# A change to a kernel

A Trainium2 kernel in raw Bass. Each change is traced through the code before it is run; then its result is given, and at the end why.

## The inputs

The reference program's inputs, by name, type and shape:

~~~text
x: float32 [6250, 256]
src: int32 [100000]
dst: int32 [100000]
edge_type_8: int32 [100000]
node_type_4: int32 [6250]
L0_gnn_k_linears: float32 [4, 256, 256]
L0_gnn_q_linears: float32 [4, 256, 256]
L0_gnn_v_linears: float32 [4, 256, 256]
L0_gnn_a_linears: float32 [4, 256, 256]
L0_gnn_relation_att: float32 [8, 4, 64, 64]
L0_gnn_relation_msg: float32 [8, 4, 64, 64]
L0_gnn_relation_pri: float32 [8, 4]
L0_gnn_skip: float32 [4]
L0_mix_Wq: float32 [256, 256]
L0_mix_Wk: float32 [256, 256]
L0_mix_Wv: float32 [256, 256]
L0_mix_Wm: float32 [256, 256]
L0_mix_W1: float32 [512, 512]
L0_mix_W2: float32 [512, 256]
L0_mix_g1: float32 [256]
L0_mix_b1: float32 [256]
L0_mix_g2: float32 [256]
L0_mix_b2: float32 [256]
L0_ffn_attention_mask: float32 [8, 1, 1, 512]
L0_ffn_wr: float32 [256, 1]
L0_ffn_br: float32 [1]
L0_ffn_w1: float32 [256, 1024]
L0_ffn_b1: float32 [1024]
L0_ffn_w2: float32 [1024, 256]
L0_ffn_b2: float32 [256]
~~~

## The kernel

This version passes the check below. Parts that the changes do not touch are left out, as marked.

~~~python
import numpy as np
import concourse.bass as bass
from concourse import mybir
f32, i32, i16, bf16 = mybir.dt.float32, mybir.dt.int32, mybir.dt.int16, mybir.dt.bfloat16
ALU = mybir.AluOpType
ACT = mybir.ActivationFunctionType
AX = mybir.AxisListType
P = 128
N, E, C = 6250, 100000, 256
NT = -(-N // P)
NP = NT * P
LAST = N - (NT - 1) * P
GT = 4
NG = -(-NT // GT)
CC = C // P
H, DK = 4, 64
R, T = 8, 4
TABLE_STEPS, MIX_STEPS = 1, 0.7
WINDOW_TILES = 18
NTS = (N + T * (P - 1)) // P
KQV = 3 * C
CH = 256
HALF = CH // P
NCH = E // CH + (1 if E % CH else 0) + NT - 1
CG = -(-NCH // P)
NCP = CG * P
EP, EF = 125, 800
EPAD = E + CH
BIG = 1e30
LN_EPS, ATT_EPS = 1e-5, 1e-6
FF = 4 * C
FC = FF // P
KK = int(0.5 * N) - 1
KT = -(-KK // P)
KLAST = KK - (KT - 1) * P
AW = C + H
def tiles_of(g):
    return list(range(g * GT, min(NT, (g + 1) * GT)))
class Engine:
    def __init__(self, nc, eng, name):
        self.e, self.sem, self.count, self.seen = eng, nc.alloc_semaphore("done_" + name), 0, {}
    def need(self, *tokens):
        for tok in tokens:
            if tok is None:
                continue
            sem, value = tok
            if self.seen.get(id(sem), 0) < value:
                self.e.wait_ge(sem, value)
                self.seen[id(sem)] = value
    def mark(self, ins):
        self.count += 1
        ins.then_inc(self.sem, 1)
        return (self.sem, self.count)
class Slot:
    def __init__(self, nc, name):
        self.sem, self.value, self.last = nc.alloc_semaphore("dma_" + name), 0, None
    def start(self, eng, ins_of, *tokens):
        eng.need(self.last, *tokens)
        self.value += 16
        ins_of().then_inc(self.sem, 16)
        self.last = (self.sem, self.value)
        return self.last
class Banks:
    def __init__(self, banks):
        self.banks, self.free, self.at = banks, [None] * len(banks), -1
    def take(self, pe):
        self.at = (self.at + 1) % len(self.banks)
        pe.need(self.free[self.at])
        return self.at, self.banks[self.at]
def sort_edges(nc, d_dst, d_row, d_sorted, d_place, d_total, room, iota_row, iota_p, pool, unsorted, *ready):
    G = nc.gpsimd
    BLOCKS = -(-E // P)
    NODES = NP + P
    NF = NODES // P
    work, dma = nc.alloc_semaphore("sort_work"), nc.alloc_semaphore("sort_dma")
    lo = 0
    def part(*shape, dt=None):
        nonlocal lo
        n = int(np.prod(shape))
        ap = room[:, lo:lo + n]
        lo += n
        ap = ap if dt is None else ap.bitcast(dt)
        return ap if len(shape) == 1 else ap.rearrange("p (a b) -> p a b", a=shape[0])
    before, same = part(P), part(2, P)
# ... lines 85 to 88 left out
    def step(ins):
        ins.then_inc(work, 1)
        G.wait_ge(work, 1)
        G.sem_clear(work)
    def move(*dmas):
        for i, ins_of in enumerate(dmas):
            ins_of().then_inc(dma, 16)
            G.wait_ge(dma, 16 * (i + 1))
        G.dma_reset(range(dma.num, dma.num + 1))
        G.sem_clear(dma)
    def at_index(i):
        return bass.IndirectOffsetOnAxis(ap=i, axis=0)
# ... lines 101 to 138 left out
        step(G.tensor_tensor(out=moved, in0=moved, in1=a[:, NF - 1:NF], op=ALU.add))
        move(lambda: G.dma_start(d_total[:, :], moved),
             lambda: G.dma_start(other, d_total.rearrange("(o e) u -> o (e u)", o=1).to_broadcast([P, P])))
        step(G.tensor_tensor(out=other, in0=other, in1=before, op=ALU.mult))
# ... lines 143 to 152 left out
def build(nc, x, src, dst, etype, ntype, kW, qW, vW, aW, att, msg, pri, skip, mWq, mWk, mWv, mWm,
# ... lines 154 to 156 left out
    V, A, G, TE = nc.vector, nc.scalar, nc.gpsimd, nc.tensor
    d_dst = nc.dram_tensor("edge_dst", (EPAD, 1), f32)
    d_row = nc.dram_tensor("edge_row", (EPAD, 1), f32)
    d_sorted = [nc.dram_tensor("sorted_" + q, (EPAD, 1), f32) for q in ("dst", "row")]
    d_place = nc.dram_tensor("next_place", (NP + P, 1), f32)
    d_total = nc.dram_tensor("block_total", (P, 1), f32)
    d_rel = nc.dram_tensor("chunk_rel", (NCP, CH), bf16)
    d_off = nc.dram_tensor("chunk_off", (2, NCP), i16)
    d_base = nc.dram_tensor("base", (NP, C), f32)
    d_ktab = nc.dram_tensor("k_table", (NP * R, C), f32)
    d_xn = nc.dram_tensor("xn", (NP, C), f32)
    d_kqv = nc.dram_tensor("kqv", (NP + NTS * P, KQV), f32)
    d_pair = nc.dram_tensor("xl_and_sum", (NP, 2 * C), f32)
    d_pick = nc.dram_tensor("picked", (KT * P + NP, 1), f32)
    d_slot = nc.dram_tensor("node_of_slot", (NTS * P, 1), f32)
    d_vtab = nc.dram_tensor("v_table", (NP * R, C), f32)
    ARENA, E_SIZE = 53200, 5400
    arena = nc.alloc_sbuf_tensor("arena", [P, ARENA], f32)
    at = [0]
    def room(n):
        lo = at[0]
        at[0] += n
        assert at[0] <= ARENA, at[0]
        return lo
    def view(lo, n, pat=None, dt=None, **kw):
        ap = arena[:, lo:lo + n]
        if dt is not None:
            ap = ap.bitcast(dt)
        return ap.rearrange(pat, **kw) if pat else ap
# ... lines 186 to 203 left out
    B_SIZE = ARENA - lo_B
    banks = [nc.alloc_psum_tensor(f"bank{i}", [P, 512], f32) for i in range(8)]
# ... lines 206 to 212 left out
    def transpose(dst_ps, src_ap):
        return TE.transpose(dst_ps, src_ap, ident)
    def rsqrt(eng_vars, y, tmp, n, tok):
        dve.need(tok)
        t = dve.mark(V.tensor_scalar(y.bitcast(i32), eng_vars.bitcast(i32), -0.5, float(0x5F3759DF), ALU.mult, ALU.add))
        for _ in range(3):
            dve.need(t)
            t = dve.mark(V.tensor_tensor(out=tmp, in0=y, in1=y, op=ALU.mult))
            dve.need(t)
            t = dve.mark(V.scalar_tensor_tensor(out=tmp, in0=tmp, scalar=-0.5, in1=eng_vars, op0=ALU.mult, op1=ALU.mult))
            dve.need(t)
            t = dve.mark(V.scalar_tensor_tensor(out=y, in0=tmp, scalar=1.5, in1=y, op0=ALU.add, op1=ALU.mult))
        return t
    sm = [small]
    def tiny(n, dt=None):
        lo = sm[0]
        sm[0] += n
        assert sm[0] <= small + 1000
        ap = arena[:, lo:lo + n]
        return ap if dt is None else ap.bitcast(dt)
    stats = tiny(GT * 6).rearrange("p (t s) -> p t s", s=6)
    mv = tiny(GT * 2).rearrange("p (t s) -> p t s", s=2)
    var, rstd, nt_tmp, shift = tiny(GT), tiny(GT), tiny(GT), tiny(GT)
    g1T, b1T = tiny(CC), tiny(CC)
    att_eps = tiny(1)
    priP = tiny(CC * R).rearrange("p (c r) -> p c r", c=CC)
    fb1T = tiny(FC)
    skn, skip_part = tiny(NT), tiny(NT)
    skipP = tiny(T)
    brP = tiny(1)
    wrT = tiny(CC)
    def ln_stats(tile_aps, tok):
        n = len(tile_aps)
        dve.need(tok)
        ts = []
        for i, ap in enumerate(tile_aps):
            ts.append(dve.mark(V.bn_stats(stats[:, i, :], ap)))
        for i in range(n):
            dve.need(ts[i])
            t = dve.mark(V.bn_aggr(mv[:, i, :], stats[:, i, :]))
        dve.need(t)
        t = dve.mark(V.tensor_scalar(var[:, 0:n], mv[:, 0:n, 1], LN_EPS, None, ALU.add))
        return rsqrt(var[:, 0:n], rstd[:, 0:n], nt_tmp[:, 0:n], n, t)
    s_small = [Slot(nc, f"small{i}") for i in range(8)]
    nsm = [0]
    def load_small(dst_ap, src_ap, *tok):
        nsm[0] += 1
        return s_small[nsm[0] % 8].start(sp, lambda: nc.sync.dma_start(dst_ap, src_ap, allow_slow_non_contiguous=True), *tok)
    lo = lo_B
    W = [view(lo + c * T * KQV, T * KQV) for c in range(CC)]; lo += CC * T * KQV
    BD = view(lo, CC * R * P, "p (c r n) -> p c r n", c=CC, r=R); lo += CC * R * P
    NGX, NKQV = 4, 3
# ... lines 265 to 268 left out
    lo = lo_B
    tabs = [view(lo + i * R * C, R * C, "p (r n) -> p r n", r=R) for i in range(2)]; lo += 2 * R * C
    NZ = 3
# ... lines 272 to 274 left out
    lo = lo_S
# ... lines 276 to 278 left out
    is_t, before, colsum, colend = (view(lo + i * T * NT, T * NT, "p (t j) -> p t j", t=T) for i in range(4)); lo += 4 * T * NT
# ... lines 280 to 290 left out
    lo = lo_E
    NX = 3
    xs = [view(lo + i * GT * C, GT * C, "p (t n) -> p t n", t=GT) for i in range(NX)]; lo += NX * GT * C
    xns = [view(lo + i * GT * C, GT * C, "p (t n) -> p t n", t=GT) for i in range(2)]; lo += 2 * GT * C
    b2row = view(lo, C); lo += C
    assert lo <= lo_E + E_SIZE
    sx = [Slot(nc, f"x{i}") for i in range(NX)]
    sbase = [Slot(nc, f"base{i}") for i in range(2)]
    t_zero = dve.mark(V.memset(xs[(NG - 1) % NX][:, :, :], 0.0))
    dve.need(t_zero)
    t = dve.mark(V.memset(ntN_i, T))
    t_n = [load_small(ntN_i[0:NT - 1, :], ntype[0:(NT - 1) * P].rearrange("(j p) -> j p", p=P), t),
           load_small(ntN_i[NT - 1:NT, 0:LAST], ntype[(NT - 1) * P:N].rearrange("(o p) -> o p", o=1), t)]
    t_b2 = load_small(b2row, b2.rearrange("(o n) -> o n", o=1).to_broadcast([P, C]))
    x_free = [None] * NX
    x_free[(NG - 1) % NX] = t_zero
    def load_x(g):
        i = g % NX
        ts = tiles_of(g)
        if g < NG - 1:
            return sx[i].start(sp, lambda: nc.sync.dma_start(
                xs[i][:, 0:len(ts), :], x[g * 512:g * 512 + len(ts) * P, :].rearrange("(t p) n -> p t n", p=P)), x_free[i])
        return sx[i].start(sp, lambda: nc.sync.dma_start(xs[i][0:LAST, 0, :], x[g * 512:N, :]), x_free[i])
    tx = [None] * NG
    for g in range(NX):
        tx[g] = load_x(g) if not (g == (NG - 1) % NX) else sx[g].start(sp, lambda: nc.sync.dma_start(
# ... lines 317 to 329 left out
    k, bank = allb.take(pe)
    tp = pe.mark(TE.transpose(bank[:, 0:NT], ntN, ident[0:NT, 0:NT]))
    dve.need(tp)
    allb.free[k] = t = dve.mark(V.tensor_copy(ntP, bank[:, 0:NT]))
    dve.need(t)
    for ty in range(T):
        t = dve.mark(V.tensor_scalar(is_t[:, ty, :], ntP, float(ty), None, ALU.is_equal))
    pe.need(t)
    k, bank = allb.take(pe)
    TE.matmul(bank[:, 0:T * NT], lhsT=tri, rhs=is_t, start=True, stop=True)
    k2, bank2 = allb.take(pe)
    tp = pe.mark(TE.matmul(bank2[:, 0:T * NT], lhsT=ones, rhs=is_t, start=True, stop=True))
    dve.need(tp)
    t = dve.mark(V.tensor_copy(before, bank[:, 0:T * NT].rearrange("p (t j) -> p t j", t=T)))
    t2 = allb.free[k] = allb.free[k2] = dve.mark(V.tensor_copy(colsum, bank2[:, 0:T * NT].rearrange("p (t j) -> p t j", t=T)))
    dve.need(t2)
    for ty in range(T):
# ... lines 347 to 358 left out
    t2 = dve.mark(V.tensor_tensor(out=colend, in0=colend, in1=colsum, op=ALU.subtract))
    dve.need(t, t2)
    t = dve.mark(V.tensor_scalar(t_first, t_first, float(P), None, ALU.mult))
    t2 = dve.mark(V.tensor_tensor(out=colend, in0=colend, in1=before, op=ALU.add))
# ... lines 363 to 372 left out
    for ty in range(1, T - 1):
        t2 = dve.mark(V.tensor_scalar(w_cmp, iota_row[:, 0:NTS], t_end[:, ty:ty + 1], None, ALU.is_ge))
# ... lines 375 to 388 left out
    for ty in range(1, T):
# ... lines 390 to 394 left out
    def place_nodes(j):
        rows = P if j < NT - 1 else LAST
        s_slot[j % 4].start(pool, lambda: G.indirect_dma_start(
            d_slot[:, :], bass.IndirectOffsetOnAxis(ap=slot_i[0:rows, j:j + 1], axis=0), node_f[0:rows, j:j + 1], None),
            t_slot, t_nf, t_pad)
    xn_free = [None, None]
    s_xn = [Slot(nc, f"xn{i}") for i in range(2)]
    pe_read = [None, None]
    t_xT = [None] * NG
    for g in range(NG):
        ts = tiles_of(g)
        n = len(ts)
        xb, xnb = xs[g % NX], xns[g % 2]
        if g == NG - 1:
            dve.need(x_free[g % NX])
            tz = dve.mark(V.memset(xb[:, 0, :], 0.0))
            x_free[g % NX] = tz
            tx[g] = load_x(g)
        t = ln_stats([xb[:, i, :] for i in range(n)], tx[g])
        dve.need(t, xn_free[g % 2], pe_read[g % 2], s_xn[g % 2].last)
        for i in range(n):
            t = dve.mark(V.tensor_scalar(xnb[:, i, :], xb[:, i, :], mv[:, i, 0:1], rstd[:, i:i + 1], ALU.subtract, ALU.mult))
        pe.need(t, t_id)
        for c in range(CC):
            k, bank = allb.take(pe)
            for i in range(n):
                ins = transpose(bank[:, i * P:(i + 1) * P], xnb[:, i, c * P:(c + 1) * P])
            tp = pe.mark(ins)
            act.need(tp)
            t_xT[g] = allb.free[k] = act.mark(A.copy(xT[:, c, g * 512:g * 512 + n * P], bank[:, 0:n * P]))
        pe_read[g % 2] = tp
        s_xn[g % 2].start(sp, lambda: nc.sync.dma_start(
            d_xn[g * 512:g * 512 + n * P, :].rearrange("(t p) n -> p t n", p=P), xnb[:, 0:n, :]), t)
        for j in ts:
            place_nodes(j)
        pool.need(t, t_b2)
        tb = pool.mark(G.tensor_tensor(out=xb[:, 0:n, :], in0=xb[:, 0:n, :], in1=xnb[:, 0:n, :], op=ALU.add))
        xn_free[g % 2] = tb
        pool.need(tb)
        tb = pool.mark(G.tensor_tensor(out=xb[:, 0:n, :], in0=xb[:, 0:n, :],
                                       in1=b2row.unsqueeze(1).to_broadcast([P, n, C]), op=ALU.add))
        x_free[g % NX] = sbase[g % 2].start(sp, lambda: nc.sync.dma_start(
            d_base[g * 512:g * 512 + n * P, :].rearrange("(t p) n -> p t n", p=P), xb[:, 0:n, :]), tb)
        if g + NX < NG - 1:
            tx[g + NX] = load_x(g + NX)
    t_base_all = [s.last for s in sbase]
    t_xn_all = [s.last for s in s_xn]
    E_free = [xn_free[0], xn_free[1], tp] + t_base_all + t_xn_all
    def load_blocks(rel, *tok):
        dve.need(*tok)
        tz = dve.mark(V.memset(BD[:, :, :, :], 0.0))
        toks = []
        for c in range(CC):
            for h2 in range(2):
                toks.append(load_small(BD[h2 * DK:(h2 + 1) * DK, c, :, h2 * DK:(h2 + 1) * DK],
                                       rel[:, 2 * c + h2, :, :].rearrange("r d e -> d r e"), tz))
        return toks
# ... lines 452 to 471 left out
    k, bank = allb.take(pe)
    tp = pe.mark(TE.transpose(bank[:, 0:NTS], slotN, ident[0:NTS, 0:NTS]))
# ... lines 474 to 481 left out
    def at_nodes(nodes, s):
        return bass.IndirectOffsetOnAxis(ap=nodes[:, s:s + 1], axis=0)
    def gather_x(s):
        s_xg[s % NGX].start(pool, lambda: G.indirect_dma_start(xg[s % NGX], None, d_xn[:, :], at_nodes(from_i, s)),
                            t_from, xg_free[s % NGX], *t_xn_all)
    def turn_x(s):
        pe.need(s_xg[s % NGX].last)
        k, bank = allb.take(pe)
        for c in range(CC):
            ins = transpose(bank[:, c * P:(c + 1) * P], xg[s % NGX][:, c * P:(c + 1) * P])
        tp = xg_free[s % NGX] = pe.mark(ins)
        act.need(tp, xgT_free[s % 2])
        t_xgT[s] = allb.free[k] = act.mark(A.copy(xgT[s % 2], bank[:, 0:C].rearrange("p (c n) -> p c n", c=CC)))
# ... lines 495 to 526 left out
        def fetch(j):
            s_zin[j % NZ].start(sp, lambda: nc.sync.dma_start(zin[j % NZ], d_kqv[j * P:(j + 1) * P, col:col + C]),
                                zin_free[j % NZ], *w_free, *t_kqv_all)
        def turn(j):
            pe.need(s_zin[j % NZ].last)
            k, bank = bk.take(pe)
            for c in range(CC):
                ins = transpose(bank[:, c * P:(c + 1) * P], zin[j % NZ][:, c * P:(c + 1) * P])
            tp = zin_free[j % NZ] = pe.mark(ins)
            act.need(tp, zT_free[j % 2], *w_free)
            t_zT[j] = bk.free[k] = act.mark(A.copy(zT[j % 2], bank[:, 0:C].rearrange("p (c n) -> p c n", c=CC)))
# ... lines 538 to 567 left out
    lo = lo_E
# ... lines 569 to 595 left out
    t2 = dve.mark(V.memset(padv[:, 2:4], 0.0))
# ... lines 597 to 602 left out
    NB = NT
# ... lines 604 to 607 left out
    k, bank = allb.take(pe)
    tp = pe.mark(TE.matmul(bank[:, 0:NB + 1], lhsT=ones[0:EP, :], rhs=cnt, start=True, stop=True))
# ... lines 610 to 652 left out
    lo = lo_E
# ... lines 654 to 680 left out
    NQ = 4
# ... lines 682 to 689 left out
    for _ in range(WINDOW_TILES):
# ... lines 691 to 700 left out
    CR = [view(b_ + i * NCP, NCP)[0:H, :] for b_ in (lo_S + 3072, lo) for i in range(2)]
    lo += 2 * NCP
    assert lo <= lo_E + E_SIZE
    def to_rows(dst_row, src_pg, *tok):
        pe.need(*tok)
        k, bank = allb.take(pe)
        for g in range(CG):
            ins = transpose(bank[0:H, g * P:(g + 1) * P], src_pg(g))
        tp = pe.mark(ins)
        dve.need(tp)
        allb.free[k] = dve.mark(V.tensor_copy(dst_row, bank[0:H, :]))
        return allb.free[k]
# ... lines 713 to 729 left out
    for r_ in (brkA, brkB, eqp, eqn):
# ... lines 731 to 734 left out
    for _ in k_table:
        pass
    k_done = list(tab_last)
    def background():
        tb_ = load_blocks(msg, *k_done)
        yield
        yield from make_table(bg, d_vtab, 2 * C, tb_, True)
        v_done.extend(tab_last)
        yield from mix()
    v_done = []
    mix_done = []
    def elu1(o, ps, tmp, tok, free):
        act.need(tok, free)
        act.mark(A.activation(tmp, ps, ACT.Exp))
        t = act.mark(A.activation(o, ps, ACT.Relu))
        dve.need(t)
        return t, dve.mark(V.scalar_tensor_tensor(out=o, in0=tmp, scalar=1.0, in1=o, op0=ALU.min, op1=ALU.add))
    def normalise(o, tiles_, tok, free):
        n = len(tiles_)
        dve.need(tok)
# ... lines 755 to 768 left out
        for i, (k, bank, j) in enumerate(tiles_):
            t = bg.free[k] = act.mark(A.activation(o[:, i, :], bank[:, j * C:(j + 1) * C], ACT.Identity,
                                                   bias=shift[:, i:i + 1], scale=rstd[:, i:i + 1]))
        normed[0] = t
        yield
    normed = [None]
    def mix():
        HM = 32
        lo = lo_B
        WKV = view(lo, CC * 2 * C, "p (c n) -> p c n", c=CC); lo += CC * 2 * C
        WQ = view(lo, CC * C, "p (c n) -> p c n", c=CC); lo += CC * C
        WM = view(lo, CC * C, "p (c n) -> p c n", c=CC); lo += CC * C
        W1 = view(lo, 4 * 512, "p (c n) -> p c n", c=4); lo += 4 * 512
        W2 = view(lo, 4 * C, "p (c n) -> p c n", c=4); lo += 4 * C
        g2row = view(lo, C); lo += C
        QT = view(lo, CC * 512, "p (c n) -> p c n", c=CC); lo += CC * 512
        HC = P // HM
        KVX = view(lo, CC * (P + HC), "p (c n) -> p c n", c=CC); lo += CC * (P + HC)
        zn = view(lo, GT * CC * HC, "p (t c h) -> p t c h", t=GT, c=CC); lo += GT * CC * HC
        bmask = view(lo, P); lo += P
        mT = view(lo, CC * 512, "p (c n) -> p c n", c=CC); lo += CC * 512
        lo_h = lo
        hT = view(lo, 4 * 512, "p (c n) -> p c n", c=4); lo += 4 * 512
        base = view(lo, GT * C, "p (t n) -> p t n", t=GT); lo += GT * C
        xh = view(lo, GT * C, "p (t n) -> p t n", t=GT); lo += GT * C
        assert lo <= lo_B + B_SIZE, (lo - lo_B, B_SIZE)
        Kb = [view(lo_h + i * C, C) for i in range(2)]
        Tb = [view(lo_h + 2 * C + i * C, C) for i in range(2)]
        VX = P + 1
        Vb = [view(lo_h + 4 * C + i * CC * VX, CC * VX, "p (c n) -> p c n", c=CC) for i in range(2)]
        tw_ = [load_small(WKV[:, :, 0:C], mWk.rearrange("(c p) n -> p c n", p=P), *v_done),
               load_small(WKV[:, :, C:2 * C], mWv.rearrange("(c p) n -> p c n", p=P), *v_done),
               load_small(WQ, mWq.rearrange("(c p) n -> p c n", p=P), *v_done),
               load_small(WM, mWm.rearrange("(c p) n -> p c n", p=P), *v_done),
               load_small(W1, mW1.rearrange("(c p) n -> p c n", p=P), *v_done),
               load_small(W2, mW2.rearrange("(c p) n -> p c n", p=P), *v_done),
               load_small(g2row, g2.rearrange("(o n) -> o n", o=1).to_broadcast([P, C]), *v_done),
               load_small(g1T, g1.rearrange("(c p) -> p c", p=P)),
               load_small(b1T, b1.rearrange("(c p) -> p c", p=P))]
        dve.need(*v_done)
        for i in range(2):
            for c in range(CC):
                t = dve.mark(V.memset(Vb[i][:, c, P:VX], 1.0))
        t_ae = dve.mark(V.memset(att_eps, ATT_EPS))
        act.need(t_ae)
        t = dve.mark(V.memset(bmask, 0.0))
        dve.need(t)
        for b in range(P // HM):
            t_bm = dve.mark(V.memset(bmask[b * HM:(b + 1) * HM, b * HM:(b + 1) * HM], 1.0))
        yield
        k_free = [t_bm, t_bm]
        pe.need(*tw_)
        for tile in range(NT):
            rows = P if tile < NT - 1 else LAST
            i = tile % 2
            k, bank = bg.take(pe)
            for c in range(CC):
# ... lines 826 to 845 left out
        for g in range(NG):
# ... lines 847 to 923 left out
            for i0 in range(0, n, 2):
                k, bank = bg.take(pe)
                for i4 in range(i0, min(n, i0 + 2)):
                    for kc in range(4):
                        ins = TE.matmul(bank[:, (i4 - i0) * C:(i4 - i0 + 1) * C], lhsT=hT[:, kc, i4 * P:(i4 + 1) * P], rhs=W2[:, kc, :],
                                        start=kc == 0, stop=kc == 3)
                tp = pe.mark(ins)
                kb += [(k, bank, j) for j in range(min(n, i0 + 2) - i0)]
                yield
            h_free = tp
            yield from normalise(xh, kb, tp, x_free_)
            dve.need(normed[0], tb_, *tw_)
            t = dve.mark(V.tensor_tensor(out=xh[:, 0:n, :], in0=xh[:, 0:n, :], in1=g2row.unsqueeze(1).to_broadcast([P, n, C]), op=ALU.mult))
            yield
            dve.need(t)
            t = dve.mark(V.tensor_tensor(out=base[:, 0:n, :], in0=base[:, 0:n, :], in1=xh[:, 0:n, :], op=ALU.add))
            x_free_ = t
            base_free = s_bw.start(sp, lambda: nc.sync.dma_start(rows_d, base[:, 0:n, :]), t)
            yield
        mix_done.extend([base_free, h_free, x_free_, mT_free, th, tmt])
    lo = lo_E
    NR = 5
    ring = [view(lo + i * HALF * C, HALF * C, "p (j n) -> p j n", j=HALF) for i in range(NR)]; lo += NR * HALF * C
    lo_E2 = lo
    RB = 4
# ... lines 949 to 957 left out
    def gather(i, table):
        g, c = divmod(i, P)
        s = i % NR
        toks = []
        for j in range(HALF):
            toks.append(s_ring[s][j].start(pool, lambda: G.indirect_dma_start(
                ring[s][:, j, :], None, table[:, :], bass.IndirectOffsetOnAxis(ap=idxE[:, g, j, c:c + 1], axis=0)),
                t_edge, t_cr, ring_free[s], *tabtok))
        got[i] = toks
    work = background()
    credit = [0.0]
    def advance(steps):
        credit[0] += steps
        while credit[0] >= 1:
            credit[0] -= 1
            next(work, None)
    tabtok[:] = k_done
    LOOK = NR - 1
    relB_free = [None, None]
    t_relB = [None, None]
    def load_relB(kb):
        s = kb % 2
        n = min(RB, NCH - kb * RB)
        t_relB[s] = s_relB[s].start(sp, lambda: nc.sync.dma_start(
            relB[s][:, 0:n, :], d_rel[kb * RB:kb * RB + n, :].rearrange("(o k) e -> o (k e)", o=1).to_broadcast([P, n * CH])),
            t_rel, t_edge, t_cr, relB_free[s])
# ... lines 984 to 990 left out
    def offsets(i, row, eng, limit):
        if i % 8 == 0:
            n = min(8, NCP - i)
            _, vals = nc.values_load_multi_w_load_instructions(
                offr[0:1, row * NCP + i:row * NCP + i + n], engines=[eng], min_val=0, max_val=limit,
                skip_runtime_bounds_check_because="a chunk's tile is at most the number of tiles")
            reg_batch[eng] = vals
        return reg_batch[eng][i % 8]
    def make_oh(i):
        s, b = i % 3, (i // RB) % 2
        dve.need(t_relB[b], oh_free[s])
        t_oh[i] = dve.mark(V.tensor_scalar(oh[s], relB[b][:, i % RB, :], iota_p, None, ALU.is_equal))
        if i % RB == RB - 1 or i == NCH - 1:
            relB_free[b] = t_oh[i]
            if (i // RB + 2) * RB < NCH:
                load_relB(i // RB + 2)
# ... lines 1007 to 1014 left out
        k, bank = fg.take(pe)
# ... lines 1016 to 1037 left out
    lo = lo_E2
    F = [view(lo + i * CH, CH) for i in range(4)]; lo += 4 * CH
    LM = view(lo, CG * H, "p (g h) -> p g h", g=CG); lo += CG * H
    FM = view(lo, CG * H, "p (g h) -> p g h", g=CG); lo += CG * H
# ... lines 1042 to 1067 left out
    allb.free = list(fg.free[0:2])
    t1 = to_rows(rLM, lambda g: LM[:, g, :], t)
    t2 = to_rows(rFM, lambda g: FM[:, g, :], t)
# ... lines 1071 to 1079 left out
    for o, r_ in ((cF, rCF), (cB, rCB)):
        k, bank = allb.take(pe)
        for g in range(CG):
            ins = TE.transpose(bank[:, g * H:(g + 1) * H], r_[:, g * P:(g + 1) * P], ident[0:H, 0:H])
        tp = pe.mark(ins)
# ... lines 1085 to 1107 left out
    lo = lo_E2
# ... lines 1109 to 1116 left out
    def finish_chunk(i, k, bank, tp):
        nonlocal t_acc
        off = offsets(i, 1, mybir.EngineType.DVE, NT * AW)
        dve.need(tp, t_acc)
        t_acc = fg.free[k] = dve.mark(V.tensor_tensor(out=acc[:, bass.ds(off, AW)], in0=acc[:, bass.ds(off, AW)], in1=bank[:, 0:AW], op=ALU.add))
# ... lines 1122 to 1144 left out
        k, bank = fg.take(pe)
# ... lines 1146 to 1153 left out
    for _ in work:
        pass
    ALLB = Banks(banks)
    ALLB.free = [t_acc] * 8
    t_a = t_in[NCH - 1][1]
    done = [t_acc, tp, t_a] + mix_done
    pe.need(*done)
    lo = lo_B
    Wa = view(lo, T * CC * C, "p (t c n) -> p t c n", t=T, c=CC); lo += T * CC * C
# ... lines 1163 to 1167 left out
    lo = lo_S
    wS, wsel, slot, slot_i = view(lo, NT), view(lo + NT, NT), view(lo + 2 * NT, NT), view(lo + 3 * NT, NT, dt=i32); lo += 4 * NT
    key, khi, klo, eqm, cum, colt, selv, lower = (view(lo + i * NT, NT) for i in range(8)); lo += 8 * NT
    RADIX = 16
# ... lines 1172 to 1177 left out
    lo = 0
    NX1 = 3
    ag = [view(lo + i * GT * C, GT * C, "p (t n) -> p t n", t=GT) for i in range(2)]; lo += 2 * GT * C
    x1 = [view(lo + i * GT * C, GT * C, "p (t n) -> p t n", t=GT) for i in range(NX1)]; lo += NX1 * GT * C
    pair = [view(lo + i * GT * 2 * C, GT * 2 * C, "p (t n) -> p t n", t=GT) for i in range(2)]; lo += 2 * GT * 2 * C
    MA = [view(lo + i * CC * T * P, CC * T * P, "p (t c n) -> p t c n", t=T, c=CC) for i in range(2)]; lo += 2 * CC * T * P
    aT = [view(lo + i * C, C, "p (c n) -> p c n", c=CC) for i in range(2)]; lo += 2 * C
    rden = view(lo, GT * H, "p (t h) -> p t h", t=GT); lo += GT * H
    assert lo <= CC * NP
    lo = lo_E
    ntr2 = [view(lo + i * 512, 512, dt=i32) for i in range(2)]; lo += 1024
    xlT = view(lo, CC * 512, "p (c n) -> p c n", c=CC); lo += CC * 512
    assert lo <= lo_E + E_SIZE
    s_b2 = [Slot(nc, f"x1in{i}") for i in range(NX1)]
    s_nt2 = [Slot(nc, f"nt2_{i}") for i in range(2)]
    s_pair, s_out = [Slot(nc, f"pair{i}") for i in range(2)], [Slot(nc, f"out{i}") for i in range(2)]
    x1_free, nt_free = [None] * NX1, [None] * 2
    ag_free, ma_free = [None] * 2, [None] * 2
    accv = acc.rearrange("p (t n) -> p t n", n=AW)
    def rows_of(d, g):
        return d[g * 512:g * 512 + len(tiles_of(g)) * P, :].rearrange("(t p) n -> p t n", p=P)
    def load_group(g):
        n, s = len(tiles_of(g)), g % 2
        valid = min(N - g * 512, n * P)
        s_b2[g % NX1].start(sp, lambda: nc.sync.dma_start(x1[g % NX1][:, 0:n, :], rows_of(d_base, g)), x1_free[g % NX1], *done)
        s_nt2[s].start(sp, lambda: nc.sync.dma_start(
            ntr2[s][:, 0:valid], ntype[g * 512:g * 512 + valid].rearrange("(o n) -> o n", o=1).to_broadcast([P, valid])), nt_free[s], *done)
        if valid < n * P:
            dve.need(nt_free[s], *done)
            tm = dve.mark(V.memset(ntr2[s][:, valid:n * P], 0))
            dve.need(tm)
    ta_ = [load_small(Wa[:, t, :, :], aW[t].rearrange("(c p) n -> p c n", p=P), *done) for t in range(T)]
    load_group(0)
    load_group(1)
    t_wr = [load_small(brP, br.rearrange("(o n) -> o n", o=1).to_broadcast([P, 1])),
            load_small(wrT, wr.rearrange("(c p) o -> p (c o)", p=P))]
    tf_ = [load_small(F1, fw1.rearrange("(c p) n -> p c n", p=P), *done),
           load_small(F2, fw2.rearrange("(c p) n -> p c n", p=P), *done),
           load_small(fb2row, fb2.rearrange("(o n) -> o n", o=1).to_broadcast([P, C]), *done),
           load_small(fb1T, fb1.rearrange("(c p) -> p c", p=P))]
    dve.need(*done)
    act.need(*done)
    def average(g):
        ts = tiles_of(g)
        n = len(ts)
        t = dve.mark(V.tensor_scalar(rden[:, 0:n, :], accv[:, ts[0]:ts[0] + n, C:AW], 0.5, None, ALU.max))
        dve.need(t)
        t = dve.mark(V.reciprocal(rden[:, 0:n, :], rden[:, 0:n, :]))
        dve.need(t, ag_free[g % 2])
        for i4 in range(n):
            t = dve.mark(V.tensor_tensor(out=ag[g % 2][:, i4, :].rearrange("p (h d) -> p h d", h=H),
                                         in0=accv[:, ts[i4], 0:C].rearrange("p (h d) -> p h d", h=H),
                                         in1=rden[:, i4, :].unsqueeze(2).to_broadcast([P, H, DK]), op=ALU.mult))
        return t
    t_ag, t_ma, t_x1, t_wS = {}, {}, {}, [None]
    def split_types(tile):
        g, i4 = divmod(tile, GT)
        s = tile % 2
        pe.need(t_ag[g])
        k, bank = ALLB.take(pe)
        for c in range(CC):
            ins = transpose(bank[:, c * P:(c + 1) * P], ag[g % 2][:, i4, c * P:(c + 1) * P])
        ag_free[g % 2] = tp = pe.mark(ins)
        act.need(tp, ma_free[s])
        ta2 = ALLB.free[k] = act.mark(A.copy(aT[s], bank[:, 0:C].rearrange("p (c n) -> p c n", c=CC)))
        dve.need(ta2, s_nt2[g % 2].last, ma_free[s])
        for ty in range(T):
            tm = dve.mark(V.scalar_tensor_tensor(
                out=MA[s][:, ty, :, :], in0=ntr2[g % 2][:, i4 * P:(i4 + 1) * P].unsqueeze(1).to_broadcast([P, CC, P]), scalar=float(ty),
                in1=aT[s], op0=ALU.is_equal, op1=ALU.mult))
        nt_free[g % 2] = t_ma[tile] = tm
    def finish_group(g):
        ts = tiles_of(g)
        n, s = len(ts), g % 2
        xb = x1[g % NX1]
        t = ln_stats([xb[:, i, :] for i in range(n)], t_x1[g])
        dve.need(t)
        t = dve.mark(V.scalar_tensor_tensor(out=shift[:, 0:n], in0=mv[:, 0:n, 0], scalar=-1.0, in1=rstd[:, 0:n], op0=ALU.mult, op1=ALU.mult))
        act.need(t, s_pair[s].last)
        for i4 in range(n):
            t_xl = act.mark(A.activation(pair[s][:, i4, 0:C], xb[:, i4, :], ACT.Identity, bias=shift[:, i4:i4 + 1], scale=rstd[:, i4:i4 + 1]))
        pool.need(t_xl, s_out[s].last, s_pair[s].last)
        t = pool.mark(G.tensor_tensor(out=pair[s][:, 0:n, C:2 * C], in0=xb[:, 0:n, :], in1=pair[s][:, 0:n, 0:C], op=ALU.add))
        x1_free[g % NX1] = t
        s_pair[s].start(sp, lambda: nc.sync.dma_start(rows_of(d_pair, g), pair[s][:, 0:n, :]), t, t_xl)
        if g < NG - 1:
            s_out[s].start(sp, lambda: nc.sync.dma_start(rows_of(out, g), pair[s][:, 0:n, C:2 * C]), t)
        else:
            s_out[s].start(sp, lambda: nc.sync.dma_start(out[g * 512:N, :], pair[s][0:LAST, 0, C:2 * C]), t)
        yield
        t_xlT = turn_rows(pair[s], n, t_xl)
        yield
        t_wS[0] = router_weight(wS[:, ts[0]:ts[0] + n], n, t_xlT)
        yield
    xlT_free = [None]
    def turn_rows(src_, n, *tok):
        pe.need(*tok)
        for c in range(CC):
            k, bank = ALLB.take(pe)
            for i4 in range(n):
                ins = transpose(bank[:, i4 * P:(i4 + 1) * P], src_[:, i4, c * P:(c + 1) * P])
            tp = pe.mark(ins)
            act.need(tp, xlT_free[0])
            tt = ALLB.free[k] = act.mark(A.copy(xlT[:, c, 0:n * P], bank[:, 0:n * P]))
        return tt
    def router_weight(o, n, tok):
        pe.need(tok, *t_wr)
        k, bank = ALLB.take(pe)
        for i4 in range(n):
            for c in range(CC):
                ins = TE.matmul(bank[:, i4:i4 + 1], lhsT=xlT[:, c, i4 * P:(i4 + 1) * P], rhs=wrT[:, c:c + 1], start=c == 0, stop=c == CC - 1)
        xlT_free[0] = tp = pe.mark(ins)
        dve.need(tp, *t_wr)
        t = ALLB.free[k] = dve.mark(V.tensor_scalar(o, bank[:, 0:n], brP, None, ALU.add))
        return t
    t_ag[0] = average(0)
    split_types(0)
    pe.need(*ta_)
    finishing = iter(())
    for g in range(NG):
        ts = tiles_of(g)
        n = len(ts)
        for i4 in range(n):
            tile = ts[i4]
            if i4 == n - 1 and g + 1 < NG:
                t_ag[g + 1] = average(g + 1)
            if tile + 1 < NT:
                split_types(tile + 1)
            pe.need(t_ma[tile])
            k, bank = ALLB.take(pe)
            for i in range(T * CC):
                ty, c = divmod(i, CC)
                ins = TE.matmul(bank[:, 0:C], lhsT=MA[tile % 2][:, ty, c, :], rhs=Wa[:, ty, c, :], start=i == 0, stop=i == T * CC - 1)
            ma_free[tile % 2] = tp = pe.mark(ins)
            next(finishing, None)
            dve.need(tp, s_b2[g % NX1].last, t_skn)
            t_x1[g] = ALLB.free[k] = dve.mark(V.scalar_tensor_tensor(
                out=x1[g % NX1][:, i4, :], in0=bank[:, 0:C], scalar=skn[:, tile:tile + 1], in1=x1[g % NX1][:, i4, :], op0=ALU.mult, op1=ALU.add))
        for _ in finishing:
            pass
        finishing = finish_group(g)
        if g + 2 < NG:
            load_group(g + 2)
    for _ in finishing:
# ... lines 1322 to 1329 left out
    t2 = dve.mark(V.tensor_scalar(lo_i, ki, 65535, None, ALU.bitwise_and))
    dve.need(t, t2)
    t = dve.mark(V.tensor_copy(khi, hi_i))
    t2 = dve.mark(V.tensor_copy(klo, lo_i))
# ... lines 1334 to 1337 left out
    for q in (khi, klo):
# ... lines 1339 to 1341 left out
        dve.need(t)
    def total(cols, tok):
        pe.need(tok)
        k, bank = ALLB.take(pe)
        tp = pe.mark(TE.matmul(bank[:, 0:cols.shape[1]], lhsT=ones, rhs=cols, start=True, stop=True))
        dve.need(tp)
        return k, bank
    def largest(src_, tok):
        dve.need(tok)
        t = dve.mark(V.memset(thr, 0.0))
# ... lines 1352 to 1367 left out
    t_tri = dve.mark(V.tensor_scalar(tri, iota_row, iota_p, None, ALU.is_gt))
    def count_before(o, mask, tok):
        pe.need(tok, t_tri)
        k, bank = ALLB.take(pe)
        TE.matmul(bank[:, 0:NT], lhsT=tri, rhs=mask, start=True, stop=True)
        tp = pe.mark(TE.matmul(bank[:, 64:64 + NT], lhsT=ones, rhs=mask, start=True, stop=True))
        dve.need(tp)
        t = dve.mark(V.tensor_copy(colt, bank[:, 64:64 + NT]))
        t2 = dve.mark(V.memset(o[:, 0:1], 0.0))
# ... lines 1377 to 1386 left out
    t2 = dve.mark(V.tensor_scalar(cum, khi, thr, 65537.0, ALU.is_gt, ALU.mult))
# ... lines 1388 to 1397 left out
    k, bank = total(cntp[:, 0:1], t)
# ... lines 1399 to 1422 left out
    k, bank = ALLB.take(pe)
    tp = pe.mark(TE.transpose(bank[:, 0:KT], pickN, ident[0:KT, 0:KT]))
    act.need(tp)
    t_picked = ALLB.free[k] = act.mark(A.copy(picked, bank[:, 0:KT]))
    KG = -(-KT // GT)
    lo = 0
    pk = [view(lo + i * GT * 2 * C, GT * 2 * C, "p (t n) -> p t n", t=GT) for i in range(2)]; lo += 2 * GT * 2 * C
    NY = 3
    yb = [view(lo + i * C, C) for i in range(NY)]; lo += NY * C
    s_pk = [[Slot(nc, f"pk{i}_{j}") for j in range(GT)] for i in range(2)]
    s_y = [Slot(nc, f"y{i}") for i in range(NY)]
    stage6 = [q.last for q in s_pair + s_out]
    pk_free, h_free = [t_slot, t_slot], None
    def picked_of(g):
        return list(range(g * GT, min(KT, (g + 1) * GT)))
    def gather_picked(g):
        for i, j in enumerate(picked_of(g)):
            s_pk[g % 2][i].start(pool, lambda: G.indirect_dma_start(
                pk[g % 2][:, i, :], None, d_pair[:, :], bass.IndirectOffsetOnAxis(ap=picked[:, j:j + 1], axis=0)),
                t_picked, pk_free[g % 2], *stage6)
# ... lines 1443 to 1445 left out
    dve.need(*tf_)
    t_xlT = turn_rows(pk[0], len(picked_of(0)), *[q.last for q in s_pk[0]])
    for g in range(KG):
        js = picked_of(g)
        n, s = len(js), g % 2
        w = n * P
        if g + 1 < KG:
            gather_picked(g + 1)
        t_w = router_weight(wsel[:, g * GT:g * GT + n], n, t_xlT)
        for oc in range(FC):
            k, bank = ALLB.take(pe)
            for c in range(CC):
                ins = TE.matmul(bank[:, 0:w], lhsT=F1[:, c, oc * P:(oc + 1) * P], rhs=xlT[:, c, 0:w], start=c == 0, stop=c == CC - 1)
            tp = pe.mark(ins)
            act.need(tp, h_free)
            th = ALLB.free[k] = act.mark(A.activation(hF[:, oc, 0:w], bank[:, 0:w], ACT.Gelu_apprx_tanh, bias=fb1T[:, oc:oc + 1]))
        xlT_free[0] = tp
        if g + 1 < KG:
            t_xlT = turn_rows(pk[1 - s], len(picked_of(g + 1)), *[q.last for q in s_pk[1 - s]])
        pe.need(th)
        for i, j in enumerate(js):
# ... lines 1467 to 1480 left out
_INS = ["x", "src", "dst", "edge_type_8", "node_type_4", "L0_gnn_k_linears", "L0_gnn_q_linears", "L0_gnn_v_linears",
# ... lines 1482 to 1484 left out
def kernel(**inputs):
# ... lines 1486 to 1490 left out
    for name in _INS:
        a = _np.ascontiguousarray(inputs[name])
        arrays["in_" + name] = a
        args.append(nc.dram_tensor("in_" + name, a.shape, mybir.dt.from_np(a.dtype), kind="ExternalInput").ap())
    o = nc.dram_tensor("out_x", (N, C), f32, kind="ExternalOutput").ap()
# ... lines 1496 to 1499 left out
~~~

## The check

Each version is built for the chip and then run in the instruction-level simulator with its race detector on. The run must end, and the outputs must be finite and agree with the reference within bounds. A version can fail by a data race, a semaphore race, a deadlock, NaN or inf, wrong values, a read of memory that it has not written, or a refusal by the build. The simulator fills memory that was never written with NaN and refuses most reads of bytes that still belong to an earlier tile. The race detector takes semaphore waits and drains, with what follows from them, as order. Queue order serves between TensorE's matmuls and transposes, except in the row-tile case below; on another engine it does not order a compute instruction's write after an earlier compute instruction's read, whatever the distance. It also counts as data races, when nothing orders them, two engines on one PSUM bank and 32-partition quadrant, reads included; two matmuls from different row tiles of one tiling mode into one bank and quadrant; and two Pool instructions in which different Q7 cores both read or both write the same 16 partitions, the cores being counted from each operand's start partition. A wait on an engine's compute instruction covers its earlier compute instructions. Most reads of SBUF or PSUM bytes last written under another tensor's name are refused, padding included.

## Change 1, to the kernel above

~~~diff
--- before.py
+++ after.py
@@ -15,7 +15,7 @@
 CC = C // P
 H, DK = 4, 64
 R, T = 8, 4
-TABLE_STEPS, MIX_STEPS = 1, 0.7
+TABLE_STEPS, MIX_STEPS = 1, 0.55
 WINDOW_TILES = 18
 NTS = (N + T * (P - 1)) // P
 KQV = 3 * C
@@ -234,13 +234,11 @@
     mv = tiny(GT * 2).rearrange("p (t s) -> p t s", s=2)
     var, rstd, nt_tmp, shift = tiny(GT), tiny(GT), tiny(GT), tiny(GT)
     g1T, b1T = tiny(CC), tiny(CC)
-    att_eps = tiny(1)
     priP = tiny(CC * R).rearrange("p (c r) -> p c r", c=CC)
     fb1T = tiny(FC)
     skn, skip_part = tiny(NT), tiny(NT)
     skipP = tiny(T)
     brP = tiny(1)
-    wrT = tiny(CC)
     def ln_stats(tile_aps, tok):
         n = len(tile_aps)
         dve.need(tok)
@@ -292,7 +290,6 @@
     NX = 3
     xs = [view(lo + i * GT * C, GT * C, "p (t n) -> p t n", t=GT) for i in range(NX)]; lo += NX * GT * C
     xns = [view(lo + i * GT * C, GT * C, "p (t n) -> p t n", t=GT) for i in range(2)]; lo += 2 * GT * C
-    b2row = view(lo, C); lo += C
     assert lo <= lo_E + E_SIZE
     sx = [Slot(nc, f"x{i}") for i in range(NX)]
     sbase = [Slot(nc, f"base{i}") for i in range(2)]
@@ -301,7 +298,7 @@
     t = dve.mark(V.memset(ntN_i, T))
     t_n = [load_small(ntN_i[0:NT - 1, :], ntype[0:(NT - 1) * P].rearrange("(j p) -> j p", p=P), t),
            load_small(ntN_i[NT - 1:NT, 0:LAST], ntype[(NT - 1) * P:N].rearrange("(o p) -> o p", o=1), t)]
-    t_b2 = load_small(b2row, b2.rearrange("(o n) -> o n", o=1).to_broadcast([P, C]))
+    shifts, s_sh = [tiny(2 * GT) for _ in range(2)], [None] * 2
     x_free = [None] * NX
     x_free[(NG - 1) % NX] = t_zero
     def load_x(g):
@@ -411,9 +408,13 @@
             x_free[g % NX] = tz
             tx[g] = load_x(g)
         t = ln_stats([xb[:, i, :] for i in range(n)], tx[g])
-        dve.need(t, xn_free[g % 2], pe_read[g % 2], s_xn[g % 2].last)
+        dve.need(t, s_sh[g % 2])
+        sh = shifts[g % 2]
+        t = dve.mark(V.scalar_tensor_tensor(out=sh[:, 0:n], in0=mv[:, 0:n, 0], scalar=-1.0, in1=rstd[:, 0:n], op0=ALU.mult, op1=ALU.mult))
+        t2 = dve.mark(V.tensor_copy(sh[:, GT:GT + n], rstd[:, 0:n]))
+        act.need(t, t2, xn_free[g % 2], pe_read[g % 2], s_xn[g % 2].last)
         for i in range(n):
-            t = dve.mark(V.tensor_scalar(xnb[:, i, :], xb[:, i, :], mv[:, i, 0:1], rstd[:, i:i + 1], ALU.subtract, ALU.mult))
+            t = s_sh[g % 2] = act.mark(A.activation(xnb[:, i, :], xb[:, i, :], ACT.Identity, bias=sh[:, i:i + 1], scale=sh[:, GT + i:GT + i + 1]))
         pe.need(t, t_id)
         for c in range(CC):
             k, bank = allb.take(pe)
@@ -427,12 +428,8 @@
             d_xn[g * 512:g * 512 + n * P, :].rearrange("(t p) n -> p t n", p=P), xnb[:, 0:n, :]), t)
         for j in ts:
             place_nodes(j)
-        pool.need(t, t_b2)
-        tb = pool.mark(G.tensor_tensor(out=xb[:, 0:n, :], in0=xb[:, 0:n, :], in1=xnb[:, 0:n, :], op=ALU.add))
-        xn_free[g % 2] = tb
-        pool.need(tb)
-        tb = pool.mark(G.tensor_tensor(out=xb[:, 0:n, :], in0=xb[:, 0:n, :],
-                                       in1=b2row.unsqueeze(1).to_broadcast([P, n, C]), op=ALU.add))
+        pool.need(t)
+        xn_free[g % 2] = tb = pool.mark(G.tensor_tensor(out=xb[:, 0:n, :], in0=xb[:, 0:n, :], in1=xnb[:, 0:n, :], op=ALU.add))
         x_free[g % NX] = sbase[g % 2].start(sp, lambda: nc.sync.dma_start(
             d_base[g * 512:g * 512 + n * P, :].rearrange("(t p) n -> p t n", p=P), xb[:, 0:n, :]), tb)
         if g + NX < NG - 1:
@@ -780,7 +777,7 @@
         WM = view(lo, CC * C, "p (c n) -> p c n", c=CC); lo += CC * C
         W1 = view(lo, 4 * 512, "p (c n) -> p c n", c=4); lo += 4 * 512
         W2 = view(lo, 4 * C, "p (c n) -> p c n", c=4); lo += 4 * C
-        g2row = view(lo, C); lo += C
+        g2row, b2row = view(lo, C), view(lo + C, C); lo += 2 * C
         QT = view(lo, CC * 512, "p (c n) -> p c n", c=CC); lo += CC * 512
         HC = P // HM
         KVX = view(lo, CC * (P + HC), "p (c n) -> p c n", c=CC); lo += CC * (P + HC)
@@ -803,14 +800,13 @@
                load_small(W1, mW1.rearrange("(c p) n -> p c n", p=P), *v_done),
                load_small(W2, mW2.rearrange("(c p) n -> p c n", p=P), *v_done),
                load_small(g2row, g2.rearrange("(o n) -> o n", o=1).to_broadcast([P, C]), *v_done),
+               load_small(b2row, b2.rearrange("(o n) -> o n", o=1).to_broadcast([P, C]), *v_done),
                load_small(g1T, g1.rearrange("(c p) -> p c", p=P)),
                load_small(b1T, b1.rearrange("(c p) -> p c", p=P))]
         dve.need(*v_done)
         for i in range(2):
             for c in range(CC):
                 t = dve.mark(V.memset(Vb[i][:, c, P:VX], 1.0))
-        t_ae = dve.mark(V.memset(att_eps, ATT_EPS))
-        act.need(t_ae)
         t = dve.mark(V.memset(bmask, 0.0))
         dve.need(t)
         for b in range(P // HM):
@@ -936,6 +932,9 @@
             t = dve.mark(V.tensor_tensor(out=xh[:, 0:n, :], in0=xh[:, 0:n, :], in1=g2row.unsqueeze(1).to_broadcast([P, n, C]), op=ALU.mult))
             yield
             dve.need(t)
+            t = dve.mark(V.tensor_tensor(out=xh[:, 0:n, :], in0=xh[:, 0:n, :], in1=b2row.unsqueeze(1).to_broadcast([P, n, C]), op=ALU.add))
+            yield
+            dve.need(t)
             t = dve.mark(V.tensor_tensor(out=base[:, 0:n, :], in0=base[:, 0:n, :], in1=xh[:, 0:n, :], op=ALU.add))
             x_free_ = t
             base_free = s_bw.start(sp, lambda: nc.sync.dma_start(rows_d, base[:, 0:n, :]), t)
@@ -1180,19 +1179,21 @@
     ag = [view(lo + i * GT * C, GT * C, "p (t n) -> p t n", t=GT) for i in range(2)]; lo += 2 * GT * C
     x1 = [view(lo + i * GT * C, GT * C, "p (t n) -> p t n", t=GT) for i in range(NX1)]; lo += NX1 * GT * C
     pair = [view(lo + i * GT * 2 * C, GT * 2 * C, "p (t n) -> p t n", t=GT) for i in range(2)]; lo += 2 * GT * 2 * C
-    MA = [view(lo + i * CC * T * P, CC * T * P, "p (t c n) -> p t c n", t=T, c=CC) for i in range(2)]; lo += 2 * CC * T * P
-    aT = [view(lo + i * C, C, "p (c n) -> p c n", c=CC) for i in range(2)]; lo += 2 * C
+    NMA = 3
+    MA = [view(lo + i * CC * T * P, CC * T * P, "p (t c n) -> p t c n", t=T, c=CC) for i in range(NMA)]; lo += NMA * CC * T * P
     rden = view(lo, GT * H, "p (t h) -> p t h", t=GT); lo += GT * H
     assert lo <= CC * NP
     lo = lo_E
     ntr2 = [view(lo + i * 512, 512, dt=i32) for i in range(2)]; lo += 1024
     xlT = view(lo, CC * 512, "p (c n) -> p c n", c=CC); lo += CC * 512
+    aT = [view(lo + i * C, C, "p (c n) -> p c n", c=CC) for i in range(NMA)]; lo += NMA * C
+    wrrow, wr_prod = view(lo, C), view(lo + C, C); lo += 2 * C
     assert lo <= lo_E + E_SIZE
     s_b2 = [Slot(nc, f"x1in{i}") for i in range(NX1)]
     s_nt2 = [Slot(nc, f"nt2_{i}") for i in range(2)]
     s_pair, s_out = [Slot(nc, f"pair{i}") for i in range(2)], [Slot(nc, f"out{i}") for i in range(2)]
     x1_free, nt_free = [None] * NX1, [None] * 2
-    ag_free, ma_free = [None] * 2, [None] * 2
+    ag_free, ma_free = [None] * 2, [None] * NMA
     accv = acc.rearrange("p (t n) -> p t n", n=AW)
     def rows_of(d, g):
         return d[g * 512:g * 512 + len(tiles_of(g)) * P, :].rearrange("(t p) n -> p t n", p=P)
@@ -1210,7 +1211,7 @@
     load_group(0)
     load_group(1)
     t_wr = [load_small(brP, br.rearrange("(o n) -> o n", o=1).to_broadcast([P, 1])),
-            load_small(wrT, wr.rearrange("(c p) o -> p (c o)", p=P))]
+            load_small(wrrow, wr.rearrange("n o -> o n").to_broadcast([P, C]), *done)]
     tf_ = [load_small(F1, fw1.rearrange("(c p) n -> p c n", p=P), *done),
            load_small(F2, fw2.rearrange("(c p) n -> p c n", p=P), *done),
            load_small(fb2row, fb2.rearrange("(o n) -> o n", o=1).to_broadcast([P, C]), *done),
@@ -1229,10 +1230,10 @@
                                          in0=accv[:, ts[i4], 0:C].rearrange("p (h d) -> p h d", h=H),
                                          in1=rden[:, i4, :].unsqueeze(2).to_broadcast([P, H, DK]), op=ALU.mult))
         return t
-    t_ag, t_ma, t_x1, t_wS = {}, {}, {}, [None]
+    t_ag, t_ma, t_x1, t_wS, pair_read = {}, {}, {}, [None], [None] * 2
     def split_types(tile):
         g, i4 = divmod(tile, GT)
-        s = tile % 2
+        s = tile % NMA
         pe.need(t_ag[g])
         k, bank = ALLB.take(pe)
         for c in range(CC):
@@ -1250,10 +1251,19 @@
         ts = tiles_of(g)
         n, s = len(ts), g % 2
         xb = x1[g % NX1]
-        t = ln_stats([xb[:, i, :] for i in range(n)], t_x1[g])
+        dve.need(t_x1[g])
+        for i in range(n):
+            t = dve.mark(V.bn_stats(stats[:, i, :], xb[:, i, :]))
+        dve.need(t)
+        for i in range(n):
+            t = dve.mark(V.bn_aggr(mv[:, i, :], stats[:, i, :]))
+        dve.need(t)
+        t = dve.mark(V.tensor_scalar(var[:, 0:n], mv[:, 0:n, 1], LN_EPS, None, ALU.add))
+        yield
+        t = rsqrt(var[:, 0:n], rstd[:, 0:n], nt_tmp[:, 0:n], n, t)
         dve.need(t)
         t = dve.mark(V.scalar_tensor_tensor(out=shift[:, 0:n], in0=mv[:, 0:n, 0], scalar=-1.0, in1=rstd[:, 0:n], op0=ALU.mult, op1=ALU.mult))
-        act.need(t, s_pair[s].last)
+        act.need(t, s_pair[s].last, pair_read[s])
         for i4 in range(n):
             t_xl = act.mark(A.activation(pair[s][:, i4, 0:C], xb[:, i4, :], ACT.Identity, bias=shift[:, i4:i4 + 1], scale=rstd[:, i4:i4 + 1]))
         pool.need(t_xl, s_out[s].last, s_pair[s].last)
@@ -1265,9 +1275,8 @@
         else:
             s_out[s].start(sp, lambda: nc.sync.dma_start(out[g * 512:N, :], pair[s][0:LAST, 0, C:2 * C]), t)
         yield
-        t_xlT = turn_rows(pair[s], n, t_xl)
-        yield
-        t_wS[0] = router_weight(wS[:, ts[0]:ts[0] + n], n, t_xlT)
+        t_wS[0] = router_weight(wS[:, ts[0]:ts[0] + n], [pair[s][:, i4, 0:C] for i4 in range(n)], t_xl)
+        pair_read[s] = t_wS[0]
         yield
     xlT_free = [None]
     def turn_rows(src_, n, *tok):
@@ -1280,35 +1289,29 @@
             act.need(tp, xlT_free[0])
             tt = ALLB.free[k] = act.mark(A.copy(xlT[:, c, 0:n * P], bank[:, 0:n * P]))
         return tt
-    def router_weight(o, n, tok):
-        pe.need(tok, *t_wr)
-        k, bank = ALLB.take(pe)
-        for i4 in range(n):
-            for c in range(CC):
-                ins = TE.matmul(bank[:, i4:i4 + 1], lhsT=xlT[:, c, i4 * P:(i4 + 1) * P], rhs=wrT[:, c:c + 1], start=c == 0, stop=c == CC - 1)
-        xlT_free[0] = tp = pe.mark(ins)
-        dve.need(tp, *t_wr)
-        t = ALLB.free[k] = dve.mark(V.tensor_scalar(o, bank[:, 0:n], brP, None, ALU.add))
-        return t
+    def router_weight(o, rows, tok):
+        dve.need(tok, *t_wr)
+        for i, r_ in enumerate(rows):
+            t = dve.mark(V.scalar_tensor_tensor(out=wr_prod, in0=r_, scalar=1.0, in1=wrrow, op0=ALU.mult, op1=ALU.mult, accum_out=o[:, i:i + 1]))
+            dve.need(t)
+        return dve.mark(V.tensor_scalar(o, o, brP, None, ALU.add))
     t_ag[0] = average(0)
     split_types(0)
+    split_types(1)
     pe.need(*ta_)
     finishing = iter(())
     for g in range(NG):
-        ts = tiles_of(g)
-        n = len(ts)
-        for i4 in range(n):
-            tile = ts[i4]
-            if i4 == n - 1 and g + 1 < NG:
+        for i4, tile in enumerate(tiles_of(g)):
+            if i4 == 1 and g + 1 < NG:
                 t_ag[g + 1] = average(g + 1)
-            if tile + 1 < NT:
-                split_types(tile + 1)
+            if tile + 2 < NT:
+                split_types(tile + 2)
             pe.need(t_ma[tile])
             k, bank = ALLB.take(pe)
             for i in range(T * CC):
                 ty, c = divmod(i, CC)
-                ins = TE.matmul(bank[:, 0:C], lhsT=MA[tile % 2][:, ty, c, :], rhs=Wa[:, ty, c, :], start=i == 0, stop=i == T * CC - 1)
-            ma_free[tile % 2] = tp = pe.mark(ins)
+                ins = TE.matmul(bank[:, 0:C], lhsT=MA[tile % NMA][:, ty, c, :], rhs=Wa[:, ty, c, :], start=i == 0, stop=i == T * CC - 1)
+            ma_free[tile % NMA] = tp = pe.mark(ins)
             next(finishing, None)
             dve.need(tp, s_b2[g % NX1].last, t_skn)
             t_x1[g] = ALLB.free[k] = dve.mark(V.scalar_tensor_tensor(
@@ -1451,7 +1454,8 @@
         w = n * P
         if g + 1 < KG:
             gather_picked(g + 1)
-        t_w = router_weight(wsel[:, g * GT:g * GT + n], n, t_xlT)
+        dve.need(*[q.last for q in s_pk[s]])
+        t_w = router_weight(wsel[:, g * GT:g * GT + n], [pk[s][:, i, 0:C] for i in range(n)], t_xlT)
         for oc in range(FC):
             k, bank = ALLB.take(pe)
             for c in range(CC):
~~~

### Trace

1. The hunks in order.
- `MIX_STEPS` goes from 0.7 to 0.55: pacing only.
- `att_eps` and `wrT` leave `tiny`.
- `b2row` leaves the E area, `t_b2` goes, and `shifts` (2 × 8 words) and `s_sh` arrive.
- In the first loop, `xnb` is written by ScalarE from `sh` copies, and Pool does one add instead of two.
- In `mix`, `b2row` sits beside `g2row` (+256 words). One load and one DVE add with a yield are added; the `att_eps` memset and `act.need(t_ae)` go.
- In the last stage `MA` and `aT` have 3 slots, with `aT`, `wrrow` and `wr_prod` in E. `finish_group` is split, `router_weight` runs on DVE, look-ahead is two tiles, and the selected rows use the same function.

2. Constants: NT = 49, NG = 13, LAST = 106; group 12 has one tile. KK = 3124, KT = 25, KG = 7.

3. First loop, g = 0. `ln_stats` ends in a DVE token; DVE writes `sh[:, 0:4]` from `mv` and `rstd`, and copies `rstd` into `sh[:, 4:8]`. ScalarE waits `t, t2`. Its reads of `xb` need the load: `ln_stats` waited `tx[g]`, and `t` follows it, so the chain holds. A [P,1] SBUF scale and bias are legal for ACTIVATE, as the Trainium skill's ScalarE page states.

4. Can g = 2 overwrite `shifts[0]` while ScalarE still reads it? `dve.need(t, s_sh[g % 2])` names the last activation of g = 0. Can g = 1 overwrite `rstd` or `mv` under the DVE reads of g = 0? Queue order does not serve here, but `dve.need(ts[i])` waits on bn_stats issued after those reads, before `bn_aggr` writes. Both close.

5. Is `xnb` safe with ScalarE as writer? At g = 2 it waits `xn_free[0]` (Pool), `pe_read[0]` and `s_xn[0].last`: all three readers. Pool rewrites `xb` after `pool.need(t)`, where t is the last activation; the DVE readers precede it. `x_free` is the store DMA, after Pool. At g = 12, `dve.need(x_free[0])` precedes the memset, the load of 106 rows follows, and all 128 partitions are written. No cycle appears: ScalarE at g waits on PE and Pool work of g − 2.

6. `b2`: `d_base` now lacks it. In `mix`, every group runs `xh *= g2row`, a wait, `xh += b2row`, a wait, then `base += xh`. The DMA of `b2row` is in `tw_`, and `dve.need(normed[0], tb_, *tw_)` precedes. The sum equals the old one.

7. Loads: `load_small` rotates 8 slots and `mix` now makes 10 loads. `Slot.start` waits `self.last` before reuse, so no wait value can be met by another increment. The B total cannot be formed because lines 186 to 203 are left out; the growth is 1 KiB.

8. Removed `act.need(t_ae)`: it ordered ScalarE after `v_done` and after the ones-column memsets of `Vb`. Does another wait replace it? PE does `pe.need(*tw_)`, whose loads waited `v_done`, and ScalarE works on PE results. `k_free = [t_bm, t_bm]` is a DVE token after every `Vb` memset; its consumer in lines 826 to 845 is left out. The ScalarE writes to `Vb` would be columns 0 to 127 against column 128, so only the PE reader matters, and it follows K work gated by `k_free` as far as printed lines show. No printed line reads `att_eps`.

9. Pacing: `for _ in work: pass` drains the generator before the last stage, so fewer steps and 13 more yields only move work.

10. Space of the last stage: ag 2048, x1 3072, pair 4096, MA 3 × 1024 = 3072, rden 16: 12304 words against CC*NP = 12544. E: 1024 + 1024 + 768 + 512 = 3328 against 5400. Both fit.

11. `aT`, `wrrow` and `wr_prod` lie where ring and second-pass buffers were. ScalarE and DVE do `need(*done)`, and the `wrrow` load takes `*done`, which holds the last accumulate, the last PE token, `t_a` and `mix_done`. `wr` is (C, 1), so `n o -> o n` gives (1, 256), broadcast to [128, 256]. It must live until the selected rows; `xlT` is at words 1024 to 2047 of E, `wrrow` at 2816 to 3071, and the printed later views start at 0, so no printed view covers it.

12. Slots of `MA`. Before the loop tiles 0 and 1 are split. Tile 0 splits 2 into slot 2 (free None). Tile 1 splits 3 into slot 0, with `ma_free[0]` the matmul of tile 0. At tile 20, split 22 goes to slot 1, freed by tile 19. At tile 46, split 48 goes to slot 0, freed by tile 45; tiles 47 and 48 split nothing. Each awaited matmul is already issued. `aT[s]` reuse waits the same PE token, and that PE work waited `t_ma`.

13. Is `t_ag[g + 1]` ready? `average` runs at i4 = 1, the first split of the next group at i4 = 2. Its `ag` buffer was last read by the split of tile 4g − 1, issued at tile 4g − 3, and `ag_free` holds it. `rden` is rewritten with no DVE wait directly before it: was the earlier read finished? A split of group g made PE wait `t_ag[g]`, ScalarE wait PE and DVE wait `ta2`. That closes it.

14. `ntr2`: group g + 1 was loaded after group g − 1, before i4 = 2 of g. `load_group(g + 2)` waits `nt_free[g % 2]`, set by the split of tile 4g + 3 at i4 = 1. Group 12 has its 22 tail columns memset and waited.

15. `finish_group`: bn_stats waits `t_x1[g]`, a DVE token covering all earlier DVE work. After the yield, `rsqrt` waits the `var` token. ScalarE reads `rstd` and `shift`; the next group overwrites them after `router_weight` has done `dve.need(t_xl)`. `pair[s]` is rewritten two groups later, after `s_pair[s].last` (behind Pool) and `pair_read[s]` (behind the DVE reads). The generator is drained before `load_group(g + 2)`, so `x1_free` is current. Banks taken: two per tile of eight, each with its free token set before return.

16. `router_weight` on DVE: two SBUF inputs starting at partition 0, fp32. `dve.need(t)` after each row orders `wr_prod` and the accumulator column, and the in-place bias add follows. Does `accum_out` sum the products? The Trainium skill's DVE pages name accumulator outputs, but do not say which reduction this builder selects for op1 = mult. A sum is the plain reading; this is the remaining doubt. Sum rounding differs from PE by fp32 rounding only.

17. Selected rows: `dve.need(*[q.last for q in s_pk[s]])` covers the gathers. Refill two groups on waits `pk_free`, whose setter is in lines 1467 to 1480; the weighting there uses `wsel`, thus follows `t_w`. `xlT_free` is now None at the first `turn_rows`, with no earlier reader of `xlT` left in this stage; afterwards it is the last F1 matmul.

18. Forecast: no unordered pair, cycle or unwritten read follows from the printed lines. The riskiest new access is the DVE read of `pair[s][:, i4, 0:C]` against ScalarE's refill, closed by `act.need(t, s_pair[s].last, pair_read[s])`. The residual risk is the meaning of `accum_out`, and unseen space in B. The version should pass.

Verdict before the run: it passes the check (chance of passing: 82 in 100).

### Result

The version failed with a data race.

~~~text
RaceCondition: Single-core race (core 0)
WRITE(arena) without proper synchronization with prior op READ(arena) which is PE instruction #4450, but this WRITE is only synchronized with PE instructions through #4439.
Prior Instruction I-40130 :  PE Matmult out=[dt.float32@bank3_set:[[512, 128], [1, 512]]] in=[dt.float32@arena_set+35637:[[53200, 128], [1, 512]], dt.float32@arena_set+42445:[[53200, 128], [1, 128]]] start_tensor_calc=True stop_tensor_calc=False tile_size=(128, 128) tile_position=(0, 0) 
Current Instruction I-40085 : ACT TensorCopy wait:S[done_pe]>=2044 out=[dt.float32@arena_set+35637:[[53200, 128], [1, 512]]] in=[dt.float32@bank6_set:[[512, 128], [1, 512]]]  update:S[done_act]++1
~~~

## Trying a fix

The write (I-40085) is ScalarE's copy from bank6 into `xlT[:, 0, 0:512]`, issued by the first `turn_rows` of the selected rows. The read (I-40130, PE #4450) stands later in the code but ran first. After the c = 0 transposes end at #4439, c = 1 takes #4440 to #4443; #4450 is then the F1 matmul of oc = 3, c = 0, into bank3. The old `router_weight` did `pe.need(tok, *t_wr)` with `t_xlT`, and so ordered the F1 matmuls too. The change made that wait `dve.need(tok, *t_wr)`, which holds nothing on PE. PE must wait for `t_xlT` before the `oc` loop in every group; `pe.need(th)` names an activation issued before the next group's copies. The other caller, in `finish_group`, has no `xlT` reader left.

~~~diff
--- before.py
+++ after.py
@@ -1457,4 +1457,5 @@
         dve.need(*[q.last for q in s_pk[s]])
         t_w = router_weight(wsel[:, g * GT:g * GT + n], [pk[s][:, i, 0:C] for i in range(n)], t_xlT)
+        pe.need(t_xlT)
         for oc in range(FC):
             k, bank = ALLB.take(pe)
~~~

`t_xlT` is the c = 1 copy on ScalarE, and a wait on it covers the c = 0 copy, so each F1 matmul follows both writes, for all seven groups. The awaited copies depend only on transposes and F1 matmuls already issued, so no cycle arises, and no space is added. What remains is the meaning of `accum_out`, whose values this run never compared, and the left-out lines that set `pk_free` and reuse space in E. These weigh moderately; a pass is likely. Chance of passing: 85 in 100.

The patched version passed the check.

The pass confirms that `pe.need(t_xlT)` cures the fault; the patched version was not run on a chip. The failing run showed the race only for the group it stopped in, and this run shows none in any group. The bounds on the outputs also bear out the summing `accum_out`. Nothing of the change is given up. The same wait at the end of `turn_rows` would also serve, but holds PE before the previous group's last matmuls.

## Why change 1 failed

The Trainium skill's overview says engines are ordered only by semaphores, so a chip could multiply stale or half-written rows. Before the change, the wait at the head of the old `router_weight` protected the F1 matmuls that PE issued after it. What was lost is read-after-write, although the message, going by execution order, calls it a write after a read. Bank waits come too late: in the first group, of `oc` 0 to 7 only 6 and 7 meet the copies' tokens.

The trace in hindsight. Step 17 went wrong. It asked whether ScalarE may overwrite `xlT` ("`xlT_free` is now None at the first `turn_rows`") and whether DVE has its gathered rows. It never asked whether PE, the reader of `xlT`, still waits for the copy.

Step 16 examined only the new DVE body. Step 8 did follow up the removed `act.need(t_ae)`, but no step listed the waits in the removed body of `router_weight`.

The call still passes `t_xlT`, which makes the order look kept. Step 18's "no unordered pair" falls with this. The counts in steps 10, 12 and 14 hold on recount, and the doubt that step 16 raised about `accum_out` was not borne out: the patched version agrees with the reference.

To carry over. When a helper moves from one engine to another, list the waits its old body made on the old engine, and for each later instruction there that reads or writes a buffer those waits guarded find the wait that still covers it. Count how many bank takes pass before a bank's free token could stand in.
